# A change to a kernel

A Trainium2 kernel in raw Bass. Each change is traced through the code before it is run; then its result is given, and at the end why.

## The inputs

The reference program's inputs, by name, type and shape:

~~~text
L0_attn_x: float32 [8, 1024, 512]
L0_attn_Wd_q_w: float32 [512, 256]
L0_attn_Wd_q_b: float32 [256]
L0_attn_Wu_q_w: float32 [256, 512]
L0_attn_Wu_q_b: float32 [512]
L0_attn_Wq_r_w: float32 [256, 512]
L0_attn_Wq_r_b: float32 [512]
L0_attn_Wk_r_w: float32 [512, 512]
L0_attn_Wk_r_b: float32 [512]
L0_attn_Wd_kv_w: float32 [512, 256]
L0_attn_Wd_kv_b: float32 [256]
L0_attn_Wu_k_w: float32 [256, 512]
L0_attn_Wu_k_b: float32 [512]
L0_attn_Wu_v_w: float32 [256, 512]
L0_attn_Wu_v_b: float32 [512]
L0_attn_Wo_w: float32 [512, 512]
L0_attn_Wo_b: float32 [512]
L0_ffn_W_r: float32 [512, 512]
L0_ffn_W_k: float32 [512, 512]
L0_ffn_W_v: float32 [512, 512]
L0_ffn_mu_r: float32 [512]
L0_ffn_mu_k: float32 [512]
~~~

## The kernel

This version passes the check below. Parts that the changes do not touch are left out, as marked.

~~~python
import itertools
from contextlib import ExitStack
import concourse.bass as bass
from concourse import mybir
F32 = mybir.dt.float32
F32R = mybir.dt.float32r
ALU = mybir.AluOpType
ACT = mybir.ActivationFunctionType
AX = mybir.AxisListType.X
B, S, D, H = 8, 1024, 512, 16
DL = 256
HD = D // H
P = 128
FC = D // P
LC = DL // P
HG = P // HD
NG = B * FC
CH = 512
TPC = CH // P
CPB = S // CH
# ... lines 21 to 25 left out
def is_first(c):
    return type(c) is int and c == 0
def fold_block(nc, sem, t, w, att, drams, x_v, x_in, x_loaded, ln):
    (wdq_d, wdkv_d, wuq_d, wqr_d, wuk_d, wuv_d, wkr_d, bdq_d, bdkv_d, buq_d, bqr_d, buk_d, bkr_d, buv_d,
     cos_d, sin_d, ident_d) = drams
    with ExitStack() as ctx:
        def sb(name, shape, dt=F32):
            return ctx.enter_context(nc.sbuf_tensor(name, shape, dt))
# ... lines 34 to 69 left out
        stats, mv, rstd, minus_half = (ln[k] for k in ("stats", "mv", "rstd", "minus_half"))
        ln_step, rstd_done, normed, transposed, xhi_done, xlo_done, half_set = (
# ... lines 72 to 240 left out
NQ = S // CH
QT = CH // P
ROWS = 3 * HD
MR = 4
# ... lines 245 to 249 left out
USE = (tiles(0, 0, HALF_TILES) + tiles(1, 0, UNIT_TILES) + [(0, HALF_TILES, 0)]
       + tiles(1, UNIT_TILES, HALF_TILES) + [(1, HALF_TILES, 0)])
USES = len(USE)
STEPS = USES
ROWS_AT = [USE.index((half, HALF_TILES, 0)) for half in range(2)]
BANK = [(sum(j < HALF_TILES for _, j, _ in USE[:u]) + (USE[u][1] == HALF_TILES)) % MR for u in range(USES)]
# ... lines 256 to 261 left out
def slot_buffers(sb, r, margin=0):
# ... lines 263 to 277 left out
            "bo": sb("bo", [P, D]), "gate3": sb("gate3", [P, D])}
# ... lines 279 to 283 left out
def raw_weights2(sb):
    return [sb("early_inverse", [P, B - 1, SC]), sb("raw_skip2", [P, FC * D - (B - 1) * SC])] + [sb(f"raw_{k}", [P, FC, D]) for k in "kr"]
def mix_start(buffers, small, raw, inverse, own, sem):
    return {
        **{k: buffers[k][:] for k in ("o_hi", "o_lo", "x_in", "bo", "gate3", "relu")},
        "o_in": own("o_in", [P, FC, CH]),
        "w_hi": {k: buffers[f"w_{k}_hi"][:] for k in "ok"},
        "w_lo": {k: buffers[f"w_{k}_lo"][:] for k in "okr"},
        "w_raw": {k: a[:] for k, a in zip("okr", raw)},
        "sums": buffers["relu"][:].rearrange("p r t -> p (r t)")[:, 0:(B - 1) * SC].rearrange("p (b c) -> p b c", b=B - 1),
        "inverse": inverse[:],
# ... lines 295 to 301 stand in the diff
        "o_stored": [sem(f"o_stored{q}") for q in range(NQ)],
        "l_stored": [sem(f"l_stored{q}") for q in range(NQ)],
# ... lines 304 to 316 stand in the diff
def load_group(sp, att, scratch, n, r):
    qh_d, ql_d, kh_d, kl_d, v_d = scratch
    for part, src in enumerate((qh_d, ql_d, qh_d)):
        for qc in range(NQ):
            sp.dma_start(att["q"][r][part * HD:(part + 1) * HD, qc, :, :].bitcast(F32),
                         src[n, :, qc * CH:(qc + 1) * CH].rearrange("(a p) t -> p a t", p=HD)).then_inc(att["loaded"][r], 16)
    for part, src in enumerate((kh_d, kh_d, kl_d)):
        sp.dma_start(att["k"][r][part * HD:(part + 1) * HD, :, :].bitcast(F32),
                     src[n].rearrange("(a p) t -> p a t", p=HD)).then_inc(att["loaded"][r], 16)
    sp.dma_start(att["v"][r][:], v_d[n]).then_inc(att["v_loaded"][r], 16)
def max_product(nc, pe, att, banks, ident, m, r, loads, u):
    half, j, kc = USE[u]
    bank = banks[BANK[u]]
    if EARLIER[u] >= 0 or not is_first(m):
        pe.wait_ge(att["m_read"], m * USES + EARLIER[u] + 1)
    if j == HALF_TILES:
        pe.wait_ge(att["m_rows"], m * 2 + half + 1)
        nc.tensor.transpose(bank[0:HALF_TILES, 0:P], att["row_max"][:, half, :], ident[:]).then_inc(att["m_scored"], 1)
        return
    if u == 0:
        pe.wait_ge(att["loaded"][r], 16 * LOADS * loads)
# ... lines 338 to 340 left out
def max_reduce(nc, dve, att, banks, m, u):
    half, j, kc = USE[u]
    bank = banks[BANK[u]]
    part_max, row_max, neg_max = att["part_max"], att["row_max"], att["neg_max"]
    dve.wait_ge(att["m_scored"], m * USES + u + 1)
# ... lines 346 to 360 left out
def project_block(nc, sem, held, t, w, x_v, x_in, x_loaded, ln, att, grouped, scratch):
# ... lines 362 to 366 left out
    RING = 4
# ... lines 368 to 371 left out
    with ExitStack() as ctx:
        def sb(name, shape, dt=F32):
            return ctx.enter_context(nc.sbuf_tensor(name, shape, dt))
# ... lines 375 to 377 left out
        stats, mv, rstd, minus_half = (ln[k] for k in ("stats", "mv", "rstd", "minus_half"))
# ... lines 379 to 387 left out
        rotated_too = ctx.enter_context(nc.psum_tensor("ps_rotated", [P, 2, CH], F32))
        ps_t = [turned[:, i, :] for i in range(TR)]
        ps_r = rotated_too[:, 0, :]
        ps_m = [two[:, i, :] for two in (turned, rotated_too) for i in range(2)]
        ps_p = [ctx.enter_context(nc.psum_tensor(f"ps_p{i}", [P, CH], F32)) for i in range(RING)]
        ln_step, rstd_done, normed, transposed, xhi_done, xlo_done = (
# ... lines 394 to 590 left out
        def _(dve):
            def statistics(c, par, loads):
                dve.wait_ge(x_loaded[par], 16 * loads)
                x = x_in[par]
                for s in range(TPC):
                    v = nc.vector.bn_stats(stats[:, s, :], x[:, s, :])
                v.then_inc(ln_step, 1)
                dve.wait_ge(ln_step, c * 3 + 1)
                dve.sem_inc(held, 1)
                for s in range(TPC):
                    v = nc.vector.bn_aggr(mv[:, s, :], stats[:, s, :])
                v.then_inc(ln_step, 1)
                dve.wait_ge(ln_step, c * 3 + 2)
                nc.vector.tensor_scalar(rstd[:, :], mv[:, :, 1], EPS, None, ALU.add).then_inc(ln_step, 1)
# ... lines 605 to 687 left out
def attend_block(nc, sem, held, t, att, scratch, o_d, l_s, inv_d, slot2, mix, x_v, wo_d, wr_d, wk_d, bo_d, mur_d, muk_d):
    KB = 2
    ROUNDS = KT // KB
    UNITS = NQ * ROUNDS
    UT = KB * HG
    TILES = UNITS * UT
    SR = 3
    PR = 3
# ... lines 696 to 698 left out
    RUN = TILES + NQ
    L_AT = 2 * UT
    HALF_RUN = ROUNDS * UT + 1
    assert RUN % SR == 0 and R3 * UNITS % PR == 0
    def is_last(n):
        return type(n) is int and n == NG - 1
    def place(e):
        return e + (e >= L_AT) + (e >= L_AT + ROUNDS * UT)
    def l_place(n, qc):
        return RUN if is_last(n) and qc == NQ - 1 else L_AT + (qc + 1) * HALF_RUN
    def taken(n, v):
# ... lines 710 to 715 stand in the diff
        l_d = l_s.rearrange("(n a) t -> n a t", a=HG)
        ctx.enter_context(nc.sbuf_tensor("slot1_place", [P, SLOT], F32, side="right"))
        group_views(att, slot2)
        qs, ks, vt, ones = att["q"], att["k"], att["v"], att["ones"]
        loaded, v_loaded, m_scored, m_read, m_stacked = (att[k] for k in ("loaded", "v_loaded", "m_scored", "m_read", "m_stacked"))
        probs = sb("probs", [P, PR, KB, HG, CH])
        pairs = sb("pairs", [P, ROUNDS, HG, CH])
        o_sb = sb("o_sb", [P, NQ, CH])
        l_sb = sb("l_sb", [P, NQ, CH])
# ... lines 725 to 730 stand in the diff
        pv_done = sem("pv_done")
        pair_done = sem("pair_done")
# ... lines 733 to 738 left out
        def rounds(step):
            for n in range(NG):
                step(n // R3, n % R3, n)
        @block.sync
        def _(sp):
            def store_o(n, qc):
                sp.wait_ge(o_out, n * NQ + qc + 1)
                sp.sem_inc(held, 1)
                sp.dma_start(o_d[n, :, qc * CH:(qc + 1) * CH], o_sb[:, qc, :]).then_inc(o_stored[qc], 16)
            def store_l(n, qc):
                sp.wait_ge(exped, taken(n, l_place(n, qc)))
                sp.sem_inc(held, 1)
                sp.dma_start(l_d[n, :, qc * CH:(qc + 1) * CH], l_sb[0:P - HD + 1:HD, qc, :]).then_inc(l_stored[qc], 16)
            def load_weight(k, src):
                sp.dma_start(mix["w_raw"][k], src.rearrange("(c p) n -> p c n", p=P)).then_inc(mix["w_loaded"][k], 16)
# ... lines 754 to 761 left out
            def first_chunk_of_the_mix():
                load_weight("o", wo_d)
# ... lines 764 to 777 stand in the diff
                    load_group(sp, att, scratch, n + 2, (r + 2) % R3)
                elif n + 2 == NG:
                    weights_of_the_mix()
                else:
                    first_chunk_of_the_mix()
# ... lines 783 to 795 stand in the diff
            for r in range(1, R3):
                sp.dma_start(ks[r][ROWS:ROWS + 1, :, :].bitcast(F32),
                             ks[0][ROWS:ROWS + 1, :, :].bitcast(F32)).then_inc(rows_set, 16)
            rounds(step)
            store_o(NG - 1, 1)
            store_l(NG - 1, 1)
        SPREAD = [[1] * UT + [0] for _ in range(UNITS)]
        SPREAD[ROUNDS][UT] = 1
        SPREAD[UNITS - 1][UT] = 1
# ... lines 805 to 810 stand in the diff
                v = place(u * UT + x)
                if u == 0 and x == 0 and type(n) is int and n == 1:
# ... lines 813 to 821 stand in the diff
                if u == 0:
                    pe.wait_ge(v_loaded[r], 16 * (i + 1))
                if w == 0 and not (is_first(n) and qc == 0):
                    pe.wait_ge(o_out, n * NQ + qc)
                pe.wait_ge(exped, taken(n, place(u * UT + UT - 1)))
                for k in range(KB):
                    kt = w * KB + k
                    for a in range(HG):
                        m = nc.tensor.matmul(ps_o[a * HD:(a + 1) * HD, :], vt[r][:, kt, a * HD:(a + 1) * HD],
                                             probs[:, (r * UNITS + u) % PR, k, a, :], start=kt == 0, stop=kt == KT - 1)
# ... lines 832 to 838 stand in the diff
                    elif k == 0:
                        pe.wait_ge(joined, 16 * (n * NQ + qc + 1))
# ... lines 841 to 852 stand in the diff
                        nc.tensor.matmul(l[a * HD:(a + 1) * HD, :], ones[:, :], pairs[:, w, a, :], start=w == 0, stop=False)
                pv(n, i, r, UNITS - 1)
                for k in range(KB):
                    for a in range(HG):
                        m = nc.tensor.matmul(l[a * HD:(a + 1) * HD, :], ones[:, :], probs[:, (r * UNITS + UNITS - 1) % PR, k, a, :],
# ... lines 858 to 884 left out
        def _(act):
            def take_o(n, qc):
                act.wait_ge(pv_done, n * UNITS + (qc + 1) * ROUNDS)
                if not is_first(n):
                    act.wait_ge(o_stored[qc], 16 * n)
                nc.scalar.copy(o_sb[:, qc, :], ps_o[:, :]).then_inc(o_out, 1)
            def take_l(n, qc):
                v = l_place(n, qc)
# ... lines 893 to 899 stand in the diff
                        take_o(n, 0)
                    if u == ROUNDS + 2:
                        take_l(n, 0)
                    if u == 1 and not is_first(n):
                        take_o(n - 1, 1)
                    if u == 2 and not is_first(n):
                        take_l(n - 1, 1)
                    if u >= PR or not is_first(n):
                        act.wait_ge(pv_done, n * UNITS + u - PR + 1)
                        qc, w = divmod(u - PR, ROUNDS)
# ... lines 910 to 916 stand in the diff
                    take_l(n, 1)
            rounds(step)
        @block.gpsimd
        def _(pool):
            def step(i, r, n):
                if is_last(n):
                    return
                for u in range(UNITS):
                    qc, w = divmod(u, ROUNDS)
                    h = n * NQ + qc
# ... lines 927 to 935 left out
                    pool.wait_ge(exped, taken(n, place(u * UT + UT - 1)))
                    nc.gpsimd.tensor_tensor(pairs[:, w, :, :], probs[:, (r * UNITS + u) % PR, 0, :, :], probs[:, (r * UNITS + u) % PR, 1, :, :],
                                            ALU.add).then_inc(pair_done, 1)
                    if w == 1:
                        pool.wait_ge(pair_done, h * ADDS + 2)
                        nc.gpsimd.dma_start(pairs[:, 1, :, :], pairs[:, 0, :, :], accum_op=ALU.add).then_inc(joined, 16)
                    if w == 3:
                        pool.wait_ge(pair_done, h * ADDS + 4)
                        nc.gpsimd.tensor_tensor(pairs[:, 3, :, :], pairs[:, 2, :, :], pairs[:, 3, :, :],
                                                ALU.add).then_inc(pair_done, 1)
            rounds(step)
        @block.vector
        def _(dve):
            def step(i, r, n):
                def weight_high(k):
                    dve.wait_ge(mix["w_loaded"][k], 16)
                    nc.vector.tensor_copy(mix["w_hi"][k], mix["w_raw"][k]).then_inc(mix["w_split_hi"], 1)
                def weight_low(k, split):
                    dve.wait_ge(mix["w_split_hi"], split)
                    nc.vector.tensor_tensor(mix["w_lo"][k], mix["w_raw"][k], mix["w_hi"][k], ALU.subtract).then_inc(mix["w_split_lo"], 1)
                def pair(u):
                    qc, w = divmod(u, ROUNDS)
                    h = n * NQ + qc
                    if w == 0 and qc == 0:
                        dve.wait_ge(joined, 16 * h)
                        dve.wait_ge(pair_done, h * ADDS)
                    elif w == 0:
                        dve.wait_ge(joined_last, 1)
                    elif w == 1:
                        dve.wait_ge(sum_done, (h - 1) * SUMS + 1)
                    elif w == 3:
                        dve.wait_ge(sum_done, h * SUMS)
                    dve.wait_ge(exped, taken(n, place(u * UT + UT - 1)))
                    nc.vector.tensor_tensor(pairs[:, w, :, :], probs[:, (r * UNITS + u) % PR, 0, :, :], probs[:, (r * UNITS + u) % PR, 1, :, :],
                                            ALU.add).then_inc(pair_done, 1)
                def pair_onto(w, h, done):
                    dve.wait_ge(pair_done, h * ADDS + w + 1)
                    nc.vector.tensor_tensor(pairs[:, w, :, :], pairs[:, w - 1, :, :], pairs[:, w, :, :], ALU.add).then_inc(done, 1)
# ... lines 974 to 979 left out
                pair(0)
                pair(1)
                pair_onto(1, n * NQ, joined_last)
                pair(2)
                dve.wait_ge(mix["inv_stored"], 16)
                weight_high("o")
                pair(3)
# ... lines 987 to 1001 stand in the diff
def mix_block(nc, sem, held, t, mix, x_v, o_d, l_d, inv_d, wv_d, out_d):
    RELU = 2
    with ExitStack() as ctx:
        def sb(name, shape, dt=F32):
            return ctx.enter_context(nc.sbuf_tensor(name, shape, dt))
        w_hi = {**mix["w_hi"], **{k: sb(f"mix_w_{k}_hi", [P, FC, D], F32R)[:] for k in "rv"}}
        w_lo = {**mix["w_lo"], "v": sb("mix_w_v_lo", [P, FC, D], F32R)[:]}
        bo, mu_r, mu_k, x_in = mix["bo"], mix["mu_r"], mix["mu_k"], mix["x_in"]
        o_in, o_hi, o_lo = mix["o_in"], mix["o_hi"], mix["o_lo"]
        xk_hi = sb("xk_hi", [P, FC, CH], F32R)
        xk_lo = sb("xk_lo", [P, FC, CH], F32R)
        xr_hi = sb("xr_hi", [P, FC, CH], F32R)
# ... lines 1014 to 1024 stand in the diff
        xT = [sb(f"xT{i}", [P, FC, CH + 1]) for i in range(2)]
        stats, mv, rstd, minus_half = (mix[k] for k in ("stats", "mv", "rstd", "minus_half"))
        ps_t = [ctx.enter_context(nc.psum_tensor(f"mix_t{i}", [P, CH], F32)) for i in range(FC)]
        ps_p = [ctx.enter_context(nc.psum_tensor(f"mix_p{i}", [P, CH], F32)) for i in range(TPC)]
        w_loaded, small_loaded, w_split_hi, w_split_lo = (mix[k] for k in ("w_loaded", "small_loaded", "w_split_hi", "w_split_lo"))
        l_loaded, inv_done, inv_stored = (mix[k] for k in ("l_loaded", "inv_done", "inv_stored"))
        x_loaded, o_loaded, inv_loaded = (mix[k] for k in ("x_loaded", "o_loaded", "inv_loaded"))
        o_div, oh_done, ol_done = (mix[k] for k in ("o_div", "oh_done", "ol_done"))
        xb_done = sem("xb_done")
        wo_done = sem("wo_done")
        x1_done = sem("x1_done")
        ln_step = sem("mix_ln_step")
# ... lines 1037 to 1052 left out
        xrh_done = sem("xrh_done")
        xrl_done = sem("xrl_done")
# ... lines 1055 to 1062 left out
        gated = sem("gated")
        out_done = sem("out_done")
# ... lines 1065 to 1073 stand in the diff
            with eng.Fori(1, last_i) as i:
                body(i, False)
# ... lines 1076 to 1089 stand in the diff
            def body(i, last):
                for par in range(CPB):
                    c = i * CPB + par
                    if not last:
                        sp.wait_ge(wo_done, c * TPC + 2 * TPC)
                        sp.sem_inc(held, 1)
# ... lines 1096 to 1101 stand in the diff
                        for s in range(TPC):
                            sp.wait_ge(out_done, c * TPC + s + 1)
# ... lines 1104 to 1112 left out
        def _(pe):
# ... lines 1114 to 1123 left out
            def project(c):
                pe.wait_ge(ol_done, c + 1)
                for s in range(TPC):
                    if type(c) is not int or c >= 2:
                        pe.wait_ge(gated, (c - 2) * TPC + s + 1)
                    by_token(s, o_hi, o_lo, "o").then_inc(wo_done, 1)
# ... lines 1130 to 1137 left out
            def body(i, last):
                for par in range(CPB):
                    c = i * CPB + par
                    more = not (last and par == CPB - 1)
                    if more:
# ... lines 1143 to 1149 stand in the diff
                        else:
                            pe.wait_ge(gated, (c - 1) * TPC + g + 1)
                        gs = slice(g * P, (g + 1) * P)
# ... lines 1153 to 1166 stand in the diff
            pe.wait_ge(w_split_lo, 1)
            project(0)
# ... lines 1169 to 1171 left out
        def _(act):
            def weights_high(k):
                act.wait_ge(w_loaded[k], 16)
                nc.scalar.copy(w_hi[k], w_raw[k]).then_inc(w_split_hi, 1)
            def o_high(c):
                act.wait_ge(o_div, c + 1)
                if not is_first(c):
                    act.wait_ge(wo_done, c * TPC)
                nc.scalar.copy(o_hi[:], o_in[:]).then_inc(oh_done, 1)
            def x_T(c, par, batch):
                for f in range(FC):
# ... lines 1183 to 1189 left out
                    nc.scalar.copy(xT[par][:, f, 1:CH + 1], ps_t[f][:, :]).then_inc(xT_done, 1)
# ... lines 1191 to 1200 left out
            def highs(c):
# ... lines 1202 to 1208 left out
                nc.scalar.copy(xr_hi[:], diff[:]).then_inc(xrh_done, 1)
            def body(i, last):
                for par in range(CPB):
                    c = i * CPB + par
                    more = not (last and par == CPB - 1)
                    def square_hi(g):
# ... lines 1215 to 1217 left out
                        nc.scalar.copy(ka_hi[:, g, :], relu[:, g % RELU, :]).then_inc(kah_done, 1)
                    for g in range(FC):
# ... lines 1220 to 1222 left out
                        nc.scalar.activation(relu[:, g % RELU, :], ps_p[g][:, :], ACT.Relu).then_inc(relu_done, 1)
# ... lines 1224 to 1226 left out
                    for s in range(TPC):
                        act.wait_ge(r_done, c * TPC + s + 1)
                        if s == 0 and not is_first(c):
                            act.wait_ge(out_stored, 32 * c)
                        nc.scalar.activation(gate[s], ps_p[s][:, :], ACT.Sigmoid).then_inc(gate_done, 1)
                    if more:
                        x_T(c + 1, 1 - par, i + par)
                        if not (last and par == CPB - 2):
                            o_high(c + 2)
                        if last and par == CPB - 2:
# ... lines 1237 to 1247 stand in the diff
        def _(pool):
            nc.gpsimd.memset(xT[0][:, :, 0:1], 0.0).then_inc(zero_done, 1)
# ... lines 1250 to 1252 left out
            def inv_std(c):
                pool.wait_ge(ln_step, c * 3 + 3)
# ... lines 1255 to 1261 stand in the diff
                nc.gpsimd.tensor_tensor(o_lo[:], o_in[:], o_hi[:], ALU.subtract).then_inc(ol_done, 1)
# ... lines 1263 to 1269 stand in the diff
                    pool.wait_ge(xr_done, c)
                pool.sem_inc(held, 1)
                nc.gpsimd.tensor_copy(xT[1][:, :, 0:1], xT[0][:, :, CH:CH + 1]).then_inc(edge_done, 1)
            def body(i, last):
                for par in range(CPB):
# ... lines 1275 to 1278 left out
                    for g in range(FC):
                        pool.wait_ge(relu_done, c * FC + g + 1)
                        nc.gpsimd.tensor_tensor(relu[:, g % RELU, :], relu[:, g % RELU, :], relu[:, g % RELU, :],
                                                ALU.mult).then_inc(sq_done, 1)
# ... lines 1283 to 1292 left out
                    for s in range(TPC):
                        pool.wait_ge(gated, c * TPC + s + 1)
                        nc.gpsimd.tensor_tensor(gate[s], gate[s], xs[par][:, s, :], ALU.add).then_inc(out_done, 1)
# ... lines 1296 to 1307 stand in the diff
            def weights_low(n):
# ... lines 1309 to 1326 stand in the diff
                    v = nc.vector.bn_aggr(mv[:, s, :], stats[:, s, :])
                v.then_inc(ln_step, 1)
                dve.wait_ge(ln_step, c * 3 + 2)
                nc.vector.tensor_scalar(rstd[:, :], mv[:, :, 1], EPS, None, ALU.add).then_inc(ln_step, 1)
            def normalise(c, par):
                x = xs[par]
                dve.wait_ge(rstd_done, c + 1)
                if not is_first(c):
                    dve.wait_ge(transposed, c * FC)
                for s in range(TPC):
                    v = nc.vector.tensor_scalar(xn[:, s, :], x[:, s, :], mv[:, s, 0:1], rstd[:, s:s + 1],
# ... lines 1338 to 1346 stand in the diff
                if par == 0:
                    dve.wait_ge(zero_done, 1)
# ... lines 1349 to 1351 left out
                nc.vector.tensor_tensor(diff[:], cur, prev, ALU.subtract).then_inc(diff_done, 1)
                dve.wait_ge(diff_done, c + 1)
                for f in range(FC):
                    v = nc.vector.scalar_tensor_tensor(mixed[:, f, :], diff[:, f, :], mu_k[:, f:f + 1], prev[:, f, :],
# ... lines 1356 to 1359 left out
                for f in range(FC):
                    if f in (0, 2):
                        free_bank(1 + f // 2)
                    v = nc.vector.scalar_tensor_tensor(diff[:, f, :], diff[:, f, :], mu_r[:, f:f + 1], prev[:, f, :],
                                                       ALU.mult, ALU.add)
                v.then_inc(xr_done, 1)
                free_bank(3)
            def quarter_shift(c, par, seen, free_bank=lambda s: None):
                mix_k, x, before = xT[1 - par][:, :, 1:CH + 1], xT[par][:, :, 1:CH + 1], xT[par][:, :, 0:CH]
                def low(f):
                    dve.wait_ge(*((xkh_done, c + 1) if f == FC - 1 else (quarter_hi, seen + f + 1)))
                    nc.vector.tensor_tensor(xk_lo[:, f, :], mix_k[:, f, :], xk_hi[:, f, :],
# ... lines 1372 to 1378 stand in the diff
                for f in range(FC):
                    dve.wait_ge(xT_done, c * FC + f + 1)
                    nc.vector.tensor_tensor(diff[:, f, :], x[:, f, :], before[:, f, :],
                                            ALU.subtract).then_inc(diff_done if f == FC - 1 else quarter_diff, 1)
                    dve.wait_ge(*((diff_done, c + 1) if f == FC - 1 else (quarter_diff, seen + f + 1)))
                    nc.vector.scalar_tensor_tensor(mix_k[:, f, :], diff[:, f, :], mu_k[:, f:f + 1], before[:, f, :],
                                                   ALU.mult, ALU.add).then_inc(xk_done if f == FC - 1 else quarter_mixed, 1)
                    if f >= 1:
                        low(f - 1)
                        free_bank(f - 1)
                low(FC - 1)
                for f in range(FC):
                    v = nc.vector.scalar_tensor_tensor(diff[:, f, :], diff[:, f, :], mu_r[:, f:f + 1], before[:, f, :],
                                                       ALU.mult, ALU.add)
                v.then_inc(xr_done, 1)
                free_bank(FC - 1)
# ... lines 1395 to 1415 stand in the diff
                        dve.wait_ge(v_done, c * TPC + s + 1)
# ... lines 1417 to 1445 stand in the diff
    def scratch(name, shape, dt):
        return nc.dram_tensor(name, shape, dt, kind="Internal").ap()
    qk = [scratch(n, (B, FC, P, S), F32) for n in ("q_hi_scratch", "q_lo_scratch", "k_hi_scratch", "k_lo_scratch")]
    v_s = scratch("v_scratch", (B, FC, P, KT, P), F32)
    o_s = scratch("o_scratch", (NG, P, S), F32)
    l_s = scratch("l_scratch", (NG * HG, S), F32)
    inv_s = scratch("inv_scratch", (NG * HG, S), F32)
    x_v = x.rearrange("b (h s p) d -> b h p s d", h=CPB, p=P)
    with ExitStack() as ctx:
        def sem(name):
            return ctx.enter_context(nc.semaphore(name))
        held = sem("held")
        def lasting(name, shape, dt=F32):
            return ctx.enter_context(nc.sbuf_tensor(name, shape, dt))
# ... lines 1460 to 1474 left out
            "loaded": [sem(f"stack_loaded{r}") for r in range(R3)],
# ... lines 1476 to 1478 left out
            "m_read": sem("m_read"),
# ... lines 1480 to 1485 left out
        with ExitStack() as early:
            def sb(name, shape, dt=F32):
                return early.enter_context(nc.sbuf_tensor(name, shape, dt))
# ... lines 1489 to 1496 left out
            x_in = [early.enter_context(nc.sbuf_tensor(f"x_in{i}", [P, TPC, D], F32, side="right")) for i in range(CPB)]
            early.enter_context(nc.sbuf_tensor("slot1_rest", [P, SLOT - CPB * TPC * D], F32, side="right"))
            x_loaded = [sem(f"x_loaded{i}") for i in range(CPB)]
            ln = {
                "xT_hi": [sb("xT_hi0", [P, FC, CH], F32R)], "xT_lo": [sb("xT_lo0", [P, FC, CH], F32R)],
                "stats": sb("ln_stats", [P, TPC, 6]), "mv": sb("ln_mv", [P, TPC, 2]),
                "rstd": sb("ln_rstd", [P, TPC]), "minus_half": sb("ln_minus_half", [P, TPC]),
                "turned": early.enter_context(nc.psum_tensor("ps_turned", [P, TR, CH], F32)),
                **{k: sem(k) for k in ("ln_step", "rstd_done", "normed", "transposed", "xhi_done", "xlo_done", "half_set")},
# ... lines 1506 to 1511 left out
        mix = mix_start({**mix0, **mix_buffers2(lasting)}, small, raw0[2:] + raw2[2:], raw2[0], lasting, sem)
# ... lines 1513 to 1515 left out
def kernel(**inputs):
# ... lines 1517 to 1519 left out
    def given(name):
# ... lines 1521 to 1552 left out
~~~

## The check

Each version is built for the chip and then run in the instruction-level simulator with its race detector on. The run must end, and the outputs must be finite and agree with the reference within bounds. A version can fail by a data race, a semaphore race, a deadlock, NaN or inf, wrong values, a read of memory that it has not written, or a refusal by the build. The simulator fills memory that was never written with NaN and refuses most reads of bytes that still belong to an earlier tile.

## Change 1, to the kernel above

~~~diff
--- before.py
+++ after.py
@@ -295,7 +295,7 @@
         **small,
         "w_loaded": {k: sem(f"w_loaded_{k}") for k in "okrv"},
         "small_loaded": sem("small_loaded"),
-        "x_loaded": sem("mix_x_loaded"), "o_loaded": sem("o_loaded"), "inv_loaded": sem("inv_loaded"),
+        "x_loaded": sem("mix_x_loaded"), "o_loaded": sem("o_loaded"), "inv_loaded": sem("inv_loaded"), "inv_loaded_1": sem("inv_loaded_1"),
         "o_div": sem("o_div"), "oh_done": sem("oh_done"), "ol_done": sem("ol_done"),
         "w_split_hi": sem("w_split_hi"), "w_split_lo": sem("w_split_lo"),
         "l_loaded": sem("l_loaded"), "inv_done": sem("inv_done"), "inv_stored": sem("inv_stored"),
@@ -304,13 +304,13 @@
     }
 def by_batch(a):
     return a.rearrange("(b h) t -> b (h t)", b=B).rearrange("b (p c) -> p b c", p=P)
-def load_inverse(sp, mix, inv_d, dst, b, par):
+def load_inverse(sp, mix, inv_d, dst, b, par, loaded="inv_loaded"):
     cs = slice(par * CH, (par + 1) * CH)
     inv_v = inv_d.rearrange("(b g a) t -> b g a t", g=FC, a=HG)
     for a in range(HG):
         sp.dma_start(dst[a * HD:(a + 1) * HD, :, :].bitcast(F32),
                      inv_v[b, :, a, cs].rearrange("(o g) t -> o g t", o=1).broadcast_to([HD, FC, CH])
-                     ).then_inc(mix["inv_loaded"], 16)
+                     ).then_inc(mix[loaded], 16)
 def load_heads(sp, mix, o_d, b, par):
     o_v = o_d.rearrange("(b g) p t -> b p g t", g=FC)
     sp.dma_start(mix["o_in"][:], o_v[b, :, :, par * CH:(par + 1) * CH]).then_inc(mix["o_loaded"], 16)
@@ -710,6 +710,10 @@
         if is_first(n):
             return v + (v < L_AT)
         return n * RUN + v
+    def in_last(n, v):
+        if is_last(n):
+            return v
+        return v - RUN if n == NG - 2 and v >= RUN else None
     with ExitStack() as ctx:
         def sb(name, shape, dt=F32):
             return ctx.enter_context(nc.sbuf_tensor(name, shape, dt))
@@ -725,6 +729,11 @@
         ps_s = [ctx.enter_context(nc.psum_tensor(f"ps_s{i}", [P, CH], F32)) for i in range(SR)]
         ps_m = [ctx.enter_context(nc.psum_tensor(f"ps_m{i}", [P, CH], F32)) for i in range(MR)]
         ps_o = ctx.enter_context(nc.psum_tensor("ps_o", [P, CH], F32))
+        wide = ps_s + ps_m
+        WR = SR + MR
+        def bank(n, v):
+            w = in_last(n, v)
+            return ps_s[v % SR] if w is None else wide[w % WR]
         rows_set = sem("rows_set")
         scored = sem("scored")
         exped = sem("exped")
@@ -764,14 +773,17 @@
                 for q in range(NQ):
                     sp.wait_ge(o_stored[q], 16 * FC)
                 load_heads(sp, mix, o_d, 0, 0)
+                sp.wait_ge(mix["inv_stored"], 16)
+                load_inverse(sp, mix, inv_d, mix["o_lo"], 0, 0)
+                load_inverse(sp, mix, inv_d, mix["w_hi"]["k"], 0, 1, "inv_loaded_1")
                 sp.dma_start(mix["bo"], bo_d.rearrange("(a n) -> a n", a=1).broadcast_to([P, D])).then_inc(mix["small_loaded"], 16)
                 sp.dma_start(mix["x_in"], x_v[0, 0]).then_inc(mix["x_loaded"], 16)
             def first_inverse_of_the_mix():
                 sp.wait_ge(mix["inv_done"], 1)
                 sp.dma_start(by_batch(inv_d)[:, 0:B - 1, :], mix["inverse"]).then_inc(mix["inv_stored"], 16)
-                sp.wait_ge(mix["inv_stored"], 16)
-                load_inverse(sp, mix, inv_d, mix["o_lo"], 0, 0)
             def step(i, r, n):
+                if is_last(n):
+                    first_inverse_of_the_mix()
                 if not is_first(n):
                     sp.wait_ge(pv_done, n * UNITS)
                 if n + 2 < NG:
@@ -783,13 +795,14 @@
                 if not is_first(n):
                     store_o(n - 1, 1)
                     store_l(n - 1, 1)
-                if is_last(n):
-                    first_inverse_of_the_mix()
-                else:
+                if not is_last(n):
                     stack_max(sp, held, att, n + 1, (r + 1) % R3, 0)
                 store_o(n, 0)
                 store_l(n, 0)
-                if not is_last(n):
+                if is_last(n):
+                    sp.wait_ge(mix["ol_done"], 1)
+                    load_heads(sp, mix, o_d, 0, 1)
+                else:
                     stack_max(sp, held, att, n + 1, (r + 1) % R3, 1)
             for s in att["v_stored"]:
                 sp.wait_ge(s, 16 * B * CPB)
@@ -805,6 +818,17 @@
         assert sum(map(sum, SPREAD)) == STEPS
         @block.tensor
         def _(pe):
+            def bank_free(n, v):
+                w = in_last(n, v)
+                if w is None:
+                    if v >= SR or not is_first(n):
+                        pe.wait_ge(exped, taken(n, v - SR))
+                elif w < SR:
+                    pe.wait_ge(exped, taken(NG - 1, w - SR))
+                elif w < WR:
+                    pe.wait_ge(m_read, NG * USES)
+                else:
+                    pe.wait_ge(exped, taken(NG - 1, w - WR))
             def scores(n, r, u, x):
                 qc, w = divmod(u, ROUNDS)
                 a, kt = x % HG, w * KB + x // HG
@@ -813,9 +837,8 @@
                     pe.wait_ge(rows_set, 16 * (R3 - 1))
                 if w == 0 and x == 0:
                     pe.wait_ge(m_stacked[qc], 16 * (n + 1))
-                if v >= SR or not is_first(n):
-                    pe.wait_ge(exped, taken(n, v - SR))
-                nc.tensor.matmul(ps_s[v % SR][:, :], ks[r][:, a, kt * P:(kt + 1) * P],
+                bank_free(n, v)
+                nc.tensor.matmul(bank(n, v)[:, :], ks[r][:, a, kt * P:(kt + 1) * P],
                                  qs[r][:, qc, a, :], start=True, stop=True).then_inc(scored, 1)
             def pv(n, i, r, u):
                 qc, w = divmod(u, ROUNDS)
@@ -832,7 +855,7 @@
                 m.then_inc(pv_done, 1)
             def sums(n, qc):
                 v = l_place(n, qc)
-                pe.wait_ge(exped, taken(n, v - SR))
+                bank_free(n, v)
                 for k, w in enumerate(SUMMED):
                     if k == 0 and is_last(n):
                         pe.wait_ge(joined_last, 1)
@@ -841,12 +864,12 @@
                     else:
                         pe.wait_ge(pair_done, (n * NQ + qc + 1) * ADDS)
                     for a in range(HG):
-                        m = nc.tensor.matmul(ps_s[v % SR][a * HD:(a + 1) * HD, :], ones[:, :], pairs[:, w, a, :],
+                        m = nc.tensor.matmul(bank(n, v)[a * HD:(a + 1) * HD, :], ones[:, :], pairs[:, w, a, :],
                                              start=k == 0, stop=k == SUMS - 1)
                     m.then_inc(sum_done, 1)
             def pv_and_sums_at_the_end(n, i, r):
-                l = ps_s[l_place(n, 1) % SR]
-                pe.wait_ge(exped, taken(n, l_place(n, 1) - SR))
+                l = bank(n, l_place(n, 1))
+                bank_free(n, l_place(n, 1))
                 for w in range(ROUNDS - 1):
                     pe.wait_ge(pair_done, (n * NQ + 1) * ADDS + w + 1)
                     for a in range(HG):
@@ -893,7 +916,7 @@
                 act.wait_ge(sum_done, (n * NQ + qc + 1) * SUMS)
                 if not is_first(n):
                     act.wait_ge(l_stored[qc], 16 * n)
-                nc.scalar.copy(l_sb[:, qc, :], ps_s[v % SR][:, :]).then_inc(exped, 1)
+                nc.scalar.copy(l_sb[:, qc, :], bank(n, v)[:, :]).then_inc(exped, 1)
             def step(i, r, n):
                 for u in range(UNITS):
                     if u == ROUNDS + 1:
@@ -910,7 +933,7 @@
                         act.wait_ge(pair_done, (n * NQ + qc) * ADDS + w + 1)
                     for x in range(UT):
                         act.wait_ge(scored, n * TILES + u * UT + x + 1)
-                        nc.scalar.activation(probs[:, (r * UNITS + u) % PR, x // HG, x % HG, :], ps_s[place(u * UT + x) % SR][:, :],
+                        nc.scalar.activation(probs[:, (r * UNITS + u) % PR, x // HG, x % HG, :], bank(n, place(u * UT + x))[:, :],
                                              ACT.Exp, scale=SCALE).then_inc(exped, 1)
                 if is_last(n):
                     take_o(n, 1)
@@ -987,15 +1010,13 @@
                 pair_onto(3, n * NQ, pair_done)
                 weight_low("o", 1)
                 pair(4)
-                weight_high("k")
+                pair(5)
                 dve.wait_ge(mix["o_loaded"], 16)
                 dve.wait_ge(mix["inv_loaded"], 16 * HG)
                 nc.vector.tensor_tensor(mix["o_in"][:], mix["o_in"][:], mix["o_lo"].bitcast(F32), ALU.mult).then_inc(mix["o_div"], 1)
-                pair(5)
-                weight_low("k", 2)
+                pair(6)
                 dve.wait_ge(mix["o_div"], 1)
                 nc.vector.tensor_copy(mix["o_hi"], mix["o_in"][:]).then_inc(mix["oh_done"], 1)
-                pair(6)
                 dve.wait_ge(mix["oh_done"], 1)
                 nc.vector.tensor_tensor(mix["o_lo"], mix["o_in"][:], mix["o_hi"], ALU.subtract).then_inc(mix["ol_done"], 1)
             rounds(step)
@@ -1014,11 +1035,12 @@
         xr_lo = sb("xr_lo", [P, FC, CH], F32R)
         ka_hi = sb("ka_hi", [P, FC, CH], F32R)
         ka_lo = sb("ka_lo", [P, FC, CH], F32R)
-        xs = [sb(f"xs{i}", [P, TPC, D]) for i in range(2)]
+        xs0 = sb("xs0", [P, TPC, D])
+        mixed = sb("mixed", [P, FC, CH])
         diff = sb("diff", [P, FC, CH])
-        mixed = sb("mixed", [P, FC, CH])
+        xs = [xs0, sb("xs1", [P, TPC, D])]
         relu = mix["relu"]
-        w_raw = {**mix["w_raw"], "v": diff[:]}
+        w_raw = {**mix["w_raw"], "v": x_in[:]}
         xn = mixed
         gate_most = sb("gate", [P, TPC - 1, D])
         gate = [gate_most[:, s, :] for s in range(TPC - 1)] + [mix["gate3"]]
@@ -1065,9 +1087,9 @@
         out_stored = sem("out_stored")
         block = ctx.enter_context(nc.Block())
         out_v = out_d.rearrange("b (h s p) d -> b h p s d", h=CPB, p=P)
-        ORDER = "okrv"
+        ORDER = "orkv"
         sums, inv = (gate[s][:, 0:SC].rearrange("p (b c) -> p b c", b=1) for s in range(2))
-        first_inverse = ka_hi
+        first_inverse = w_hi["k"]
         last_i = B - 1
         def chunks(eng, body):
             body(0, False)
@@ -1076,14 +1098,12 @@
             body(last_i, True)
         @block.sync
         def _(sp):
-            load_heads(sp, mix, o_d, 0, 1)
-            load_inverse(sp, mix, inv_d, first_inverse, 0, 1)
-            sp.dma_start(diff[:], wv_d.rearrange("(c p) n -> p c n", p=P)).then_inc(w_loaded["v"], 16)
+            sp.dma_start(xs[1][:], x_v[0, 1]).then_inc(x_loaded, 16)
+            sp.wait_ge(xb_done, TPC)
+            sp.dma_start(x_in[:], wv_d.rearrange("(c p) n -> p c n", p=P)).then_inc(w_loaded["v"], 16)
             for stored in mix["l_stored"] + mix["o_stored"]:
                 sp.wait_ge(stored, 16 * NG)
             sp.dma_start(sums, by_batch(l_d)[:, B - 1:B, :]).then_inc(l_loaded, 16)
-            sp.wait_ge(xb_done, TPC)
-            sp.dma_start(x_in[:], x_v[0, 1]).then_inc(x_loaded, 16)
             sp.wait_ge(inv_done, 2)
             sp.dma_start(by_batch(inv_d)[:, B - 1:B, :], inv).then_inc(inv_stored, 16)
             sp.wait_ge(inv_stored, 32)
@@ -1096,6 +1116,8 @@
                         load_heads(sp, mix, o_d, i + 1, par)
                         load_inverse(sp, mix, inv_d, o_lo, i + 1, par)
                         sp.wait_ge(xb_done, c * TPC + 2 * TPC)
+                        if is_first(c):
+                            sp.wait_ge(w_split_lo, len(ORDER))
                         sp.sem_inc(held, 1)
                         sp.dma_start(x_in[:], x_v[i + 1, par]).then_inc(x_loaded, 16)
                     if last and par == CPB - 1:
@@ -1143,7 +1165,7 @@
                         project(c + 1)
                     pe.wait_ge(xkl_done, c + 1)
                     if is_first(c):
-                        pe.wait_ge(w_split_lo, 2)
+                        pe.wait_ge(w_split_lo, 3)
                     for g in range(FC):
                         if more:
                             pe.wait_ge(x1_done, (c + 1) * TPC + g + 1)
@@ -1153,14 +1175,14 @@
                         product(ps_p[g][:, :], lambda f: w_hi["k"][:, f, gs], lambda f: w_lo["k"][:, f, gs],
                                 lambda f: xk_hi[:, f, :], lambda f: xk_lo[:, f, :]).then_inc(k_done, 1)
                     pe.wait_ge(xrl_done, c + 1)
-                    if is_first(c):
-                        pe.wait_ge(w_split_lo, len(ORDER))
                     for s in range(TPC):
                         pe.wait_ge(relu_done, c * TPC + s + 1)
                         by_token(s, xr_hi, xr_lo, "r").then_inc(r_done, 1)
                     if more:
                         transposes(c + 1)
                     pe.wait_ge(kal_done, c * FC + FC)
+                    if is_first(c):
+                        pe.wait_ge(w_split_lo, len(ORDER))
                     for s in range(TPC):
                         pe.wait_ge(gate_done, c * TPC + s + 1)
                         by_token(s, ka_hi, ka_lo, "v").then_inc(v_done, 1)
@@ -1237,11 +1259,13 @@
                             quarter_highs(c + 1, 1 - par, FC - 1)
                         else:
                             highs(c + 1)
-            for k in ORDER[2:]:
-                weights_high(k)
+            weights_high("r")
+            act.wait_ge(o_div, 2)
+            weights_high("k")
             o_high(1)
             x_T(0, 0, 0)
             quarter_highs(0, 0, 0)
+            weights_high("v")
             act.wait_ge(inv_stored, 32)
             chunks(act, body)
         @block.gpsimd
@@ -1255,7 +1279,7 @@
                 nc.gpsimd.tensor_tensor(rstd[:, :], rstd[:, :], minus_half[:, :], ALU.pow).then_inc(rstd_done, 1)
             def divide(c):
                 pool.wait_ge(o_loaded, 16 * (c + 1))
-                pool.wait_ge(inv_loaded, 16 * HG * (c + 1))
+                pool.wait_ge(inv_loaded, 16 * HG * c)
                 nc.gpsimd.tensor_tensor(o_in[:], o_in[:], o_lo[:].bitcast(F32), ALU.mult).then_inc(o_div, 1)
             def o_low(c):
                 pool.wait_ge(oh_done, c + 1)
@@ -1263,7 +1287,8 @@
             def add_bias(c, par, s):
                 if s == 0:
                     pool.wait_ge(x_loaded, 16 * (c + 1))
-                nc.gpsimd.tensor_tensor(xs[par][:, s, :], x_in[:, s, :], bo[:, :], ALU.add).then_inc(xb_done, 1)
+                given = xs[par] if type(c) is int and c == 1 else x_in
+                nc.gpsimd.tensor_tensor(xs[par][:, s, :], given[:, s, :], bo[:, :], ALU.add).then_inc(xb_done, 1)
             def edge(c):
                 pool.wait_ge(xT_done, c * FC + FC)
                 if not is_first(c):
@@ -1296,12 +1321,11 @@
                         if two_more:
                             pool.wait_ge(out_done, c * TPC + s + 1)
                             add_bias(c + 2, par, s)
-            for s in range(TPC):
-                add_bias(0, 0, s)
+            for c in range(CPB):
+                for s in range(TPC):
+                    add_bias(c, c, s)
             inv_std(0)
             edge(0)
-            for s in range(TPC):
-                add_bias(1, 1, s)
             chunks(pool, body)
         @block.vector
         def _(dve):
@@ -1309,18 +1333,17 @@
                 k = ORDER[n]
                 dve.wait_ge(w_split_hi, n + 1)
                 nc.vector.tensor_tensor(w_lo[k], w_raw[k], w_hi[k], ALU.subtract).then_inc(w_split_lo, 1)
-            def residual(c, par):
+            def residual(c, par, s):
                 x = xs[par]
-                for s in range(TPC):
-                    dve.wait_ge(xb_done, c * TPC + s + 1)
-                    dve.wait_ge(wo_done, c * TPC + s + 1)
-                    nc.vector.tensor_tensor(x[:, s, :], ps_p[s][:, :], x[:, s, :], ALU.add).then_inc(x1_done, 1)
-            def statistics(c, par):
-                x = xs[par]
-                for s in range(TPC):
-                    dve.wait_ge(x1_done, c * TPC + s + 1)
-                    v = nc.vector.bn_stats(stats[:, s, :], x[:, s, :])
-                v.then_inc(ln_step, 1)
+                dve.wait_ge(xb_done, c * TPC + s + 1)
+                dve.wait_ge(wo_done, c * TPC + s + 1)
+                nc.vector.tensor_tensor(x[:, s, :], ps_p[s][:, :], x[:, s, :], ALU.add).then_inc(x1_done, 1)
+            def row_stats(c, par, s):
+                dve.wait_ge(x1_done, c * TPC + s + 1)
+                v = nc.vector.bn_stats(stats[:, s, :], xs[par][:, s, :])
+                if s == TPC - 1:
+                    v.then_inc(ln_step, 1)
+            def statistics(c):
                 dve.wait_ge(ln_step, c * 3 + 1)
                 dve.sem_inc(held, 1)
                 for s in range(TPC):
@@ -1338,9 +1361,15 @@
                                                 ALU.subtract, ALU.mult)
                 v.then_inc(normed, 1)
             def norm(c, par):
-                if not (type(c) is int and c == 1):
-                    residual(c, par)
-                statistics(c, par)
+                for s in range(TPC):
+                    if not (type(c) is int and c == 1):
+                        residual(c, par, s)
+                        if s >= 2:
+                            row_stats(c, par, s - 2)
+                shift_low_r(c - 1)
+                for s in range(0 if type(c) is int and c == 1 else TPC - 2, TPC):
+                    row_stats(c, par, s)
+                statistics(c)
                 normalise(c, par)
             def shift(c, par, batch, free_bank=lambda s: None):
                 dve.wait_ge(xT_done, c * FC + FC)
@@ -1372,7 +1401,6 @@
                                             ALU.subtract).then_inc(xkl_done if f == FC - 1 else quarter_lo, 1)
                 if is_first(c):
                     dve.wait_ge(zero_done, 1)
-                    dve.wait_ge(w_split_lo, len(ORDER))
                 else:
                     dve.wait_ge(edge_done, B)
                     dve.wait_ge(xrl_done, c)
@@ -1395,21 +1423,23 @@
             def shift_low_r(c):
                 dve.wait_ge(xrh_done, c + 1)
                 nc.vector.tensor_tensor(xr_lo[:], diff[:], xr_hi[:], ALU.subtract).then_inc(xrl_done, 1)
-            def shift_low(c):
+            def shift_low_k(c):
                 dve.wait_ge(xkh_done, c + 1)
                 nc.vector.tensor_tensor(xk_lo[:], mixed[:], xk_hi[:], ALU.subtract).then_inc(xkl_done, 1)
-                dve.wait_ge(xrh_done, c + 1)
-                nc.vector.tensor_tensor(xr_lo[:], diff[:], xr_hi[:], ALU.subtract).then_inc(xrl_done, 1)
             def body(i, last):
                 for par in range(CPB):
                     c = i * CPB + par
                     more = not (last and par == CPB - 1)
                     def square_lo(g):
                         dve.wait_ge(kah_done, c * FC + g + 1)
+                        if g == 0 and is_first(c):
+                            dve.wait_ge(w_split_lo, len(ORDER))
                         nc.vector.tensor_tensor(ka_lo[:, g, :], relu[:, g % RELU, :], ka_hi[:, g, :],
                                                 ALU.subtract).then_inc(kal_done, 1)
                     if more:
                         norm(c + 1, 1 - par)
+                    else:
+                        shift_low_r(c)
                     for g in range(FC):
                         square_lo(g)
                     def gated_value(s):
@@ -1417,29 +1447,34 @@
                         nc.vector.tensor_tensor(gate[s], ps_p[s][:, :], gate[s], ALU.mult).then_inc(gated, 1)
                     if last and par == CPB - 2:
                         quarter_shift(c + 1, 1 - par, FC - 1, gated_value)
-                        shift_low_r(c + 1)
                     elif more:
                         shift(c + 1, 1 - par, i if par == 0 else i + 1, gated_value)
-                        shift_low(c + 1)
+                        shift_low_k(c + 1)
                     else:
                         for s in range(TPC):
                             gated_value(s)
+            weights_low(1)
+            dve.wait_ge(o_loaded, 32)
+            dve.wait_ge(mix["inv_loaded_1"], 16 * HG)
+            nc.vector.tensor_tensor(o_in[:], o_in[:], first_inverse.bitcast(F32), ALU.mult).then_inc(o_div, 1)
+            residual(0, 0, 0)
+            residual(0, 0, 1)
+            row_stats(0, 0, 0)
             weights_low(2)
-            residual(0, 0)
-            statistics(0, 0)
-            dve.wait_ge(o_loaded, 32)
-            dve.wait_ge(inv_loaded, 32 * HG)
-            nc.vector.tensor_tensor(o_in[:], o_in[:], first_inverse[:].bitcast(F32), ALU.mult).then_inc(o_div, 1)
+            residual(0, 0, 2)
+            row_stats(0, 0, 1)
+            row_stats(0, 0, 2)
+            residual(0, 0, 3)
+            row_stats(0, 0, 3)
+            statistics(0)
             normalise(0, 0)
             dve.wait_ge(oh_done, 2)
             nc.vector.tensor_tensor(o_lo[:], o_in[:], o_hi[:], ALU.subtract).then_inc(ol_done, 1)
-            weights_low(3)
             dve.wait_ge(small_loaded, 16 * 3)
-            quarter_shift(0, 0, 0)
-            residual(1, 1)
+            quarter_shift(0, 0, 0, lambda s: residual(1, 1, s))
             dve.wait_ge(l_loaded, 32)
             nc.vector.reciprocal(inv, sums).then_inc(inv_done, 1)
-            shift_low_r(0)
+            weights_low(3)
             chunks(dve, body)
 def block_program(nc, x, wdqT, bdq, wuq, buq, wqr, bqr, wkr, bkr, wdkvT, bdkv, wuk, buk, wuv, buv, wo, bo,
                   wrT, wkT, wvT, mu_r, mu_k, cos, sin, ident, out):
~~~

### Trace

1. The diff, in its order:
- `mix_start`, `load_inverse`: new semaphore `inv_loaded_1`, and a parameter choosing which semaphore is raised.
- `in_last`, `wide`, `bank`, `bank_free`: the last group's score tiles rotate over `ps_s` and `ps_m`, 7 banks.
- Attend's sync queue: `inverse` stored earlier; both first inverses loaded into `o_lo` and `w_hi["k"]`; heads of chunk 1 loaded after `ol_done`.
- Attend's vector queue: the split of weight k is removed.
- `mix_block` buffers: order is now `xs0`, `mixed`, `diff`, `xs1`; raw v lives in `x_in`; `ORDER` is "orkv".
- Mix's sync queue: `xs[1]` is loaded first under `x_loaded`; wv goes into `x_in` after `xb_done`.
- PE, ACT, Pool: thresholds on `w_split_lo`, `o_div`, `inv_loaded`, and `add_bias` over both chunks.
- Vector: residual and statistics interleaved, `shift_low_r` moved.

2. Bank rotation. HG = 4, UT = 8, ROUNDS = 4, UNITS = 8, TILES = 64, RUN = 66, L_AT = 16, NG = 32. In group 31, w = 0, 1, 2 waits `taken(31, w - 3)`, which is slots 63, 64, 65 of group 30 in `ps_s[w]`. w = 7 waits for slot 0, the same `wide[0]`. The sums of group 30, half 1, have `l_place` = 82, so w = 16 and `wide[2]`, after slot 9, also `wide[2]`. The final sums have w = 66, `wide[3]`, after slot 59, also `wide[3]`. Writer and reader both use `bank(n, v)`. The rotation is consistent.

3. Can w = 3 deadlock on `m_read >= NG * USES`? USES is 66, and the last use sits in `SPREAD[7][UT]`. If PE issued unit 0 of group 31 ahead of that slot, it would wait for its own later instruction. The PE loop is among the left-out lines, so its order cannot be fixed. It stays a small risk.

4. Attend's sync queue in group 31. `first_inverse_of_the_mix` waits `inv_done` 1, then raises `inv_stored` to 16. `first_chunk_of_the_mix` runs after `pv_done >= 248`, so groups up to 30 have finished with their slots. Its `wait_ge(inv_stored, 16)` orders the DRAM store before the two loads. The vector queue waits `inv_loaded >= 64`; the second set raises `inv_loaded_1`, so it cannot fill that count. `load_heads(0, 1)` follows `ol_done` 1, and the vector queue had by then passed `o_loaded >= 16`. Closed.

5. Weight counts. `w_split_hi`: o 1, r 2, k 3, v 4. `weights_low(1)` waits 2, `weights_low(2)` waits 3, `weights_low(3)` waits 4. PE needs `w_split_lo` 1 for o, 3 before k and r, 4 before v; one vector queue raises them in this order. ACT overwrites `w_hi["k"]` only after `o_div` 2, which the multiply reading `first_inverse` raises. These agree.

6. Raw v in `x_in`. Sync waits `xb_done >= 4`, so Pool has read chunk 0 of x before wv lands. The next x goes to `x_in` only after `w_split_lo >= 4`; that low part follows ACT's high part. `x_in` is [128, 4, 512] F32, the shape `diff` had. Pool's divide of chunk 2 waits `inv_loaded >= 128`: 64 from chunk 0 and 64 from chunk 2. Correct.

7. Vector queue, first trips. `weights_low(1)`, multiply for chunk 1, residuals and statistics of chunk 0, then `o_lo` after `oh_done` 2, raising `ol_done` 2. `quarter_shift` calls `residual(1, 1, s)`, which needs `wo_done` 5 to 8 from `project(1)`, whose need is `ol_done` 2, already raised. `shift_low_r(0)` comes in `norm(1)` before its row statistics. A middle trip, `norm(2)`, puts `shift_low_r(1)` after the residuals of chunk 2; PE's printed `project(c + 1)` precedes its `xrl_done` wait. At the last chunk the `else` branch does `shift_low_r(15)`. No cycle appears.

8. `x_loaded`. Increments in order: attend issues `sp.dma_start(mix["x_in"], x_v[0, 0])`, +16. Mix now begins with `sp.dma_start(xs[1][:], x_v[0, 1]).then_inc(x_loaded, 16)`, +16. The first wait is Pool's `x_loaded >= 16` in `add_bias(0, 0, 0)`, inside the mix block. Before the change the second load came after `wait_ge(xb_done, TPC)`, so the first had been consumed. That wait now stands after the second load.

9. Could something else prove the first load landed before the second is issued? Sync's printed waits in between are `o_out`, `exped` and `ol_done`; none rests on `x_loaded`. `ol_done` comes from `o_loaded` and `inv_loaded`, other DMAs. The Trainium skill's DMA page states that completion is not FIFO per issuing engine, and that two DMAs in flight sharing one semaphore let a wait pass on mixed increments. With both in flight and, say, 10 increments of the first load and 6 of the second, Pool passes 16 while part of `x_in` is missing. Only a full DMA drain at the block's end would close this, and no printed line shows one, as far as this trace sees; the mix block's own waits on `o_stored` and `l_stored` suggest that stores may still run there.

10. Buffer order. Taking both blocks from one left base, attend has `probs` at 0 to 48 KiB, `pairs` at 48 to 80, `o_sb` at 80 to 84, `l_sb` at 84 to 88. Mix has three weights to 24, six buffers to 72, `xs0` to 80, `mixed` at 80 to 88, `diff` to 96, `xs1` to 104. So the early load into `xs1` avoids `o_sb`, but `mixed` lies on it. `normalise(0, 0)` writes `xn = mixed` after `rstd_done` 1 alone; the sync wait for `o_stored` and `l_stored` is not in that printed chain. Previously that place held `xs1`, filled only after `x_loaded` 32, whose load followed the stored waits. The final stores may therefore still be reading `o_sb` or `l_sb`: a second possible fault, a data race met later in time.

11. Weighing. The bank rotation, weight counts and chunk order close on printed lines. The left-out PE loop leaves a small deadlock risk. Two gaps remain: the shared `x_loaded`, met at Pool's wait for 16 in the mix block, and `mixed` over the outgoing stores, reached only after the statistics. Both depend on DMAs not being drained between blocks. The first met would be Pool's wait for 16, which increments of two unordered loads can satisfy; a semaphore race is the forecast.

Verdict before the run: it fails with a semaphore race (chance of passing: 36 in 100).

### Result

The version passed the check. It also gave the right result on a Trainium2 chip.

## Why change 1 passed

A near version failed with a semaphore race:

~~~text
SemaphoreRace: DVE (I-25841) waits for semaphore $163 inv_loaded >= 64, which can be met by SP (I-4064) (incremented it to 16), SP (I-4065) (incremented it to 32), SP (I-4066) (incremented it to 48), SP (I-4067) (incremented it to 64) and also by SP (I-4068) (incremented it to 80), SP (I-4069) (incremented it to 96), SP (I-4070) (incremented it to 112), SP (I-4071) (incremented it to 128): on hardware the wait may pass after either.
~~~

From that version to this one (the hunks that bear on the fault; one other is left out):

~~~diff
--- before.py
+++ after.py
@@ -296,5 +296,5 @@
         "w_loaded": {k: sem(f"w_loaded_{k}") for k in "okrv"},
         "small_loaded": sem("small_loaded"),
-        "x_loaded": sem("mix_x_loaded"), "o_loaded": sem("o_loaded"), "inv_loaded": sem("inv_loaded"),
+        "x_loaded": sem("mix_x_loaded"), "o_loaded": sem("o_loaded"), "inv_loaded": sem("inv_loaded"), "inv_loaded_1": sem("inv_loaded_1"),
         "o_div": sem("o_div"), "oh_done": sem("oh_done"), "ol_done": sem("ol_done"),
         "w_split_hi": sem("w_split_hi"), "w_split_lo": sem("w_split_lo"),
@@ -305,5 +305,5 @@
 def by_batch(a):
     return a.rearrange("(b h) t -> b (h t)", b=B).rearrange("b (p c) -> p b c", p=P)
-def load_inverse(sp, mix, inv_d, dst, b, par):
+def load_inverse(sp, mix, inv_d, dst, b, par, loaded="inv_loaded"):
     cs = slice(par * CH, (par + 1) * CH)
     inv_v = inv_d.rearrange("(b g a) t -> b g a t", g=FC, a=HG)
@@ -311,5 +311,5 @@
         sp.dma_start(dst[a * HD:(a + 1) * HD, :, :].bitcast(F32),
                      inv_v[b, :, a, cs].rearrange("(o g) t -> o g t", o=1).broadcast_to([HD, FC, CH])
-                     ).then_inc(mix["inv_loaded"], 16)
+                     ).then_inc(mix[loaded], 16)
 def load_heads(sp, mix, o_d, b, par):
     o_v = o_d.rearrange("(b g) p t -> b p g t", g=FC)
@@ -776,5 +776,5 @@
                 sp.wait_ge(mix["inv_stored"], 16)
                 load_inverse(sp, mix, inv_d, mix["o_lo"], 0, 0)
-                load_inverse(sp, mix, inv_d, mix["w_hi"]["k"], 0, 1)
+                load_inverse(sp, mix, inv_d, mix["w_hi"]["k"], 0, 1, "inv_loaded_1")
                 sp.dma_start(mix["bo"], bo_d.rearrange("(a n) -> a n", a=1).broadcast_to([P, D])).then_inc(mix["small_loaded"], 16)
                 sp.dma_start(mix["x_in"], x_v[0, 0]).then_inc(mix["x_loaded"], 16)
@@ -1279,5 +1280,5 @@
             def divide(c):
                 pool.wait_ge(o_loaded, 16 * (c + 1))
-                pool.wait_ge(inv_loaded, 16 * HG * (c + 1))
+                pool.wait_ge(inv_loaded, 16 * HG * c)
                 nc.gpsimd.tensor_tensor(o_in[:], o_in[:], o_lo[:].bitcast(F32), ALU.mult).then_inc(o_div, 1)
             def o_low(c):
@@ -1455,5 +1456,5 @@
             weights_low(1)
             dve.wait_ge(o_loaded, 32)
-            dve.wait_ge(inv_loaded, 32 * HG)
+            dve.wait_ge(mix["inv_loaded_1"], 16 * HG)
             nc.vector.tensor_tensor(o_in[:], o_in[:], first_inverse.bitcast(F32), ALU.mult).then_inc(o_div, 1)
             residual(0, 0, 0)
~~~

The easiest place to break was the early pair of inverse loads. The sync queue now issues four DMAs into `mix["o_lo"]` and four into `mix["w_hi"]["k"]` back to back, while the vector queue waits `mix["inv_loaded"], 16 * HG`, that is 64, before it multiplies by `o_lo`.

In the near version all eight raised `inv_loaded`. The message gives exactly that: the wait for 64 can be met by I-4064 to I-4067 (16 to 64) and also by I-4068 to I-4071 (80 to 128). The skill's DMA page gives the same rule for the chip: with two DMAs in flight on one semaphore, a wait may pass before the earlier data has landed.

Here `load_inverse(..., 0, 1, "inv_loaded_1")` gives the second four their own count. The multiply of chunk 1 waits `inv_loaded_1` at 64, and `divide(c)` waits `16 * HG * c`: 128 for chunk 2, made of 64 from chunk 0 and 64 from chunk 2.

Before the change the second set was issued in the mix block, and the vector wait for 64 stood in attend. The other new sharing, `x_loaded`, was accepted by the checker.

The trace in hindsight. Step 9 went wrong. It said "Only a full DMA drain at the block's end would close this, and no printed line shows one", and step 11 turned that open point into the forecast. It overlooked that ACT's `take_o(31, 1)` waits for `store_o(30, 1)`, which sync issues behind the first load, and that sync waits `o_out` 64 before the second. The printed code closes the point, so it supported no leading forecast. The pass shows that the checker found the two `x_loaded` increments ordered enough.

Step 10's second fault, `mixed` on the place of `o_sb` and `l_sb`, rests on a common left base that is not printed. The buffer order it describes is in the passing version, and no race was reported there.

Step 4 did find the real hazard and closed it correctly: "the second set raises `inv_loaded_1`, so it cannot fill that count". The counts in steps 2, 5 and 6 hold on recount.

To carry over. When a load is moved forward beside another on the same semaphore, check that no wait for the first can be met by the second, then recount every later threshold. Where two increments straddle a block boundary whose ordering is not printed, treat the race as possible rather than as the finding.
